# A change to a kernel

A Trainium2 kernel in Tile. Each change is traced through the code before it is run; then its result is given, and at the end why.

## The reference

~~~python
import numpy as np
import jax
import jax.numpy as jnp
def _softmax(x, axis=-1):
    return jax.nn.softmax(x, axis=axis)
def _gelu(x):
    return jax.nn.gelu(x, approximate=True)
def _silu(x):
    return jax.nn.silu(x)
def _sigmoid(x):
    return jax.nn.sigmoid(x)
def _layernorm(x, axis=-1, eps=1e-05):
    m = jnp.mean(x, axis=axis, keepdims=True)
    v = jnp.var(x, axis=axis, keepdims=True)
    return (x - m) / jnp.sqrt(v + eps)
def _scatter_add(tgt, idx, src, axis=0):
    return tgt.at[idx].add(src)
def _segment_sum(src, seg, n):
    return jax.ops.segment_sum(src, seg, n)
kernel_name = 'mk_xattn_seq_d1_seqx_r2_d3dc25'
def setup_inputs(seed: int=0):
    np.random.seed(seed)
    _w = jnp.asarray
    def _rec_inputs():
        import jax
        import jax.numpy as jnp
        _rk = jax.random.key(seed)
        x = -0.0003929 + 0.9999 * jax.random.normal(jax.random.fold_in(_rk, 1), (8, 512, 1024), jnp.float32)
        _lenS = 512 - jax.random.randint(jax.random.fold_in(_rk, 7), (8,), 0, max(1, 512 // 4) + 1, jnp.int32)
        _lenS2 = 512 - jax.random.randint(jax.random.fold_in(_rk, 8), (8,), 0, max(1, 512 // 4) + 1, jnp.int32)
        _ctx_2048P = jax.random.normal(jax.random.fold_in(_rk, 11), (8, 16, 1024), jnp.float32)
        _ctx_2048c = jax.random.dirichlet(jax.random.fold_in(_rk, 511), 0.3 * jnp.ones((16,), jnp.float32), (8, 512))
        _ctx_2048t = jnp.einsum('bsk,bkd->bsd', _ctx_2048c, _ctx_2048P)
        _ctx_2048t = _ctx_2048t * jax.lax.rsqrt(jnp.mean(jnp.square(_ctx_2048t)) + 1e-12) * 0.953939
        ctx_2048 = 2.81802e-05 + 1.00001 * (_ctx_2048t + 0.3 * jax.random.normal(jax.random.fold_in(_rk, 611), (8, 512, 1024), jnp.float32))
        return (x, ctx_2048)
    x, ctx_2048 = _rec_inputs()
    def _L0_xattn_setup():
        import jax, jax.numpy as jnp
        import numpy as np
        B, C1, C2, N = (8, 512, 512, 1024)
        D = C2 // 8
        key = jax.random.key(seed)
        ks = jax.random.split(key, 8)
        s1 = 1.0 / np.sqrt(C1)
        s2 = 1.0 / np.sqrt(C2)
        return {'x1': jax.random.normal(ks[0], (B, C1, N), jnp.float32), 'x2': jax.random.normal(ks[1], (B, C2, N), jnp.float32), 'Wq': jax.random.uniform(ks[2], (D, C1), jnp.float32, -s1, s1), 'bq': jax.random.uniform(ks[3], (D,), jnp.float32, -s1, s1), 'Wk': jax.random.uniform(ks[4], (D, C2), jnp.float32, -s2, s2), 'bk': jax.random.uniform(ks[5], (D,), jnp.float32, -s2, s2), 'Wv': jax.random.uniform(ks[6], (C1, C2), jnp.float32, -s2, s2), 'bv': jax.random.uniform(ks[7], (C1,), jnp.float32, -s2, s2)}
    _L0_xattn_all = _L0_xattn_setup()
    _L0_xattn_in = {k: v for k, v in _L0_xattn_all.items() if k in ('Wq', 'bq', 'Wk', 'bk', 'Wv', 'bv')}
    del _L0_xattn_all
    return {'x': x, 'ctx_2048': ctx_2048, 'L0_xattn_Wq': _L0_xattn_in['Wq'], 'L0_xattn_bq': _L0_xattn_in['bq'], 'L0_xattn_Wk': _L0_xattn_in['Wk'], 'L0_xattn_bk': _L0_xattn_in['bk'], 'L0_xattn_Wv': _L0_xattn_in['Wv'], 'L0_xattn_bv': _L0_xattn_in['bv']}
def reference(x, ctx_2048, L0_xattn_Wq, L0_xattn_bq, L0_xattn_Wk, L0_xattn_bk, L0_xattn_Wv, L0_xattn_bv):
    import jax
    import jax.numpy as jnp
    def _L0_xattn_ref(x1, x2, Wq, bq, Wk, bk, Wv, bv):
        import jax, jax.numpy as jnp
        import numpy as np
        B, C1, C2, N = (8, 512, 512, 1024)
        D = C2 // 8
        q = jnp.einsum('bcn,dc->bnd', x1, Wq) + bq
        k = jnp.einsum('bcn,dc->bdn', x2, Wk) + bk[:, None]
        v = jnp.einsum('bcn,dc->bdn', x2, Wv) + bv[:, None]
        attn = jax.nn.softmax(jnp.einsum('bnd,bdm->bnm', q, k), axis=2)
        attn_out = jnp.einsum('bcm,bnm->bcn', v, attn)
        return attn_out + x1
    x = _L0_xattn_ref(x, ctx_2048, L0_xattn_Wq, L0_xattn_bq, L0_xattn_Wk, L0_xattn_bk, L0_xattn_Wv, L0_xattn_bv)
    return x
_drawn_inputs = setup_inputs
def setup_inputs(seed=0):
    import zlib
    import numpy as np
    out = dict(_drawn_inputs(seed))
    spreads = {}
    factors = {'L0_xattn_bq': 2.746, 'L0_xattn_bk': 8.0}
    for name, (base, spread) in spreads.items():
        noise = np.random.default_rng([zlib.crc32(name.encode()), seed]).standard_normal(out[name].shape)
        drawn = base * np.exp(spread * noise) if base else spread * noise
        out[name] = jnp.asarray(drawn.astype(out[name].dtype))
    for name, factor in factors.items():
        out[name] = (out[name] * factor).astype(out[name].dtype)
    return out
~~~

## The kernel

This version passes the check below. Parts that the changes do not touch are left out, as marked.

~~~python
from contextlib import ExitStack
import concourse.bass as bass
import concourse.tile as tile
from concourse import mybir
from concourse.bass import ts
from concourse.bass_isa import ReduceOp
from concourse._compat import with_exitstack
F32 = mybir.dt.float32
AF = mybir.ActivationFunctionType
ALU = mybir.AluOpType
@with_exitstack
def kernel_body(
    ctx: ExitStack,
    tc: tile.TileContext,
    x1: bass.AP,
    x2: bass.AP,
    x2T: bass.AP,
    wqk: bass.AP,
    bqk: bass.AP,
    wvT: bass.AP,
    bv: bass.AP,
    out: bass.AP,
):
    nc = tc.nc
    P = 128
    B, C, N = x1.shape
    D = wqk.shape[3]
    CT = C // P
    H = 512
    MH = N // P // 2
    WARM = 12
    lo, hi = slice(0, D), slice(D, 2 * D)
    const = ctx.enter_context(tc.tile_pool(name="const", bufs=1))
    sb = ctx.enter_context(tc.tile_pool(name="sb", bufs=1))
    dram = ctx.enter_context(
        tc.tile_pool(name="dram", bufs=2, space=bass.MemoryType.DRAM)
    )
    ps_s = ctx.enter_context(
        tc.tile_pool(name="ps_s", bufs=2, space=bass.MemoryType.PSUM)
    )
    ps_a = ctx.enter_context(
        tc.tile_pool(name="ps_a", bufs=1, space=bass.MemoryType.PSUM)
    )
    wqk_sb = const.tile([P, 2, CT, D], F32, name="wqk_sb")
    bqk_sb = const.tile([P, 2], F32, name="bqk_sb")
    wq_sb, wk_sb = wqk_sb[:, 0], wqk_sb[:, 1]
    bq_sb, bk_sb = bqk_sb[:, 0:1], bqk_sb[:, 1:2]
    bv_sb = const.tile([P, CT], F32, name="bv_sb")
    w = {
        k: const.tile([P, 2, C // 2], F32, name=f"w_{k}")
        for k in ("11", "12", "21", "22", "S1", "S2", "S4")
    }
    def load_values():
# ... lines 54 to 56 left out
    def left_sums(a, *ks):
        for k in ks:
            if k == "S3":
                nc.vector.tensor_tensor(a["21"], a["11"], a["21"], ALU.subtract)
                a["S3"] = a["21"]
            elif k == "S4":
                nc.vector.scalar_tensor_tensor(a[k], a["12"], -1.0, a["S2"], ALU.mult, ALU.subtract)
            else:
                x, y, op = {"S1": ("21", "22", ALU.add), "S2": ("11", "S1", ALU.subtract)}[k]
                nc.vector.tensor_tensor(a[k], a[x], a[y], op)
    def value_sums(*ks):
        for k in ks:
            out, x, y, op = {
                "S1": ("S1", "21", "22", ALU.add),
                "S2": ("S2", "S1", "11", ALU.subtract),
                "S3": ("21", "11", "21", ALU.subtract),
                "S4": ("S4", "12", "S2", ALU.subtract),
            }[k]
            nc.vector.tensor_tensor(w[out], w[x], w[y], op)
        w["S3"] = w["21"]
    class Batch:
        def __init__(self, b):
            self.b = b
            self.a, self.e, self.t, self.y, self.o = {}, {}, {}, {}, {}
            self.mx, self.top, self.den, self.few, self.rden, self.row = {}, {}, {}, {}, {}, {}
            self.tmp, self.bank = {}, {}
            self.inner = {}
    def load_x(s, x):
        s.x = sb.tile([P, CT, N], F32, tag="x", name=f"x_{s.b}_{x.tensor.name}")
        for c in range(CT):
            nc.sync.dma_start(s.x[:, c, :], x[s.b, ts(c, P), :])
    def load_a(s, *ks):
        for k in ks:
            s.a[k] = sb.tile(
                [P, MH, C // 2], F32, tag=f"a{k}", name=f"a{k}_{s.b}", bufs=1 + (k[0] == "2")
            )
            nc.sync.dma_start(s.a[k], x2T[s.b, int(k[0]) - 1, int(k[1]) - 1])
    def sum_a(s, *ks):
        for k in ks:
            if k != "S3":
                s.a[k] = sb.tile([P, MH, C // 2], F32, tag=f"a{k}", name=f"a{k}_{s.b}")
        left_sums(s.a, *ks)
    def begin_s1(s):
        s.a["S1"] = sb.tile([P, MH, C // 2], F32, tag="aS1", name=f"aS1_{s.b}")
# ... lines 101 to 103 left out
    def negate(s, k):
        if k == "S2":
            s.a[k] = sb.tile([P, MH, C // 2], F32, tag="aS2", name=f"aS2_{s.b}")
        else:
            s.a[k] = s.a["21"]
        nc.scalar.mul(s.a[k], s.a["S1" if k == "S2" else "21"], -1.0)
    def add_11(s, k):
        nc.gpsimd.dma_start(s.a[k], x2T[s.b, 0, 0], accum_op=ALU.add)
    def project(s, nm, w_sb, bank=None):
        if bank:
            ps = ps_a.tile([P, H], F32, tag=bank, name=f"ps_{nm}_{s.b}")
        else:
            ps = ps_s.tile([P, 2, H], F32, tag="sc", name=f"ps_{nm}_{s.b}")[:, 0, :]
# ... lines 117 to 126 left out
    def queries(s, bank=None):
        ps = project(s, "q", wq_sb, bank)
        s.q = sb.tile([P, N], F32, tag="q", name=f"q_{s.b}", bufs=2)
        def evict():
            halves = ((0, lo, hi), (1, hi, lo))
            for h, r, o in halves:
                nc.scalar.activation(
                    s.q[r, ts(h, H)], ps[r, :], AF.Identity, bias=bq_sb[r, :]
                )
            for h, r, o in halves:
                nc.sync.dma_start(s.q[o, ts(h, H)], s.q[r, ts(h, H)])
        return evict
    def keys(s, bank=None):
        ps = project(s, "k", wk_sb, bank)
        s.k = sb.tile([P, H], F32, tag="k", name=f"k_{s.b}", bufs=2)
        nc.scalar.activation(s.k, ps, AF.Identity, bias=bk_sb)
    def scores(s, h, i, bank=None):
        if i == 0:
            s.e[h] = sb.tile([P, 2, MH, H], F32, tag=f"e{h}", name=f"e_{s.b}_{h}")
        e = s.e[h]
        if bank:
            whole = None
            ps = [
                ps_a.tile([P, H], F32, tag=f"{bank}{g}", name=f"ps_s{bank}{g}_{s.b}_{h}_{i}")
                for g in range(2)
            ]
        else:
            whole = ps_s.tile([P, 2, H], F32, tag="sc", name=f"ps_s_{s.b}_{h}_{i}")
            ps = [whole[:, g, :] for g in range(2)]
        for g, r in ((0, lo), (1, hi)):
            nc.tensor.matmul(
                ps[g], s.k[r, ts(i, P)], s.q[r, ts(h, H)], start=True, stop=True
            )
        def copy(*halves):
            if bank:
                for g in halves or range(2):
                    nc.scalar.copy(e[:, g, i, :], ps[g])
            else:
                nc.scalar.copy(e[:, :, i, :], whole)
        copy.ps = ps
        return copy
    def fold(s, h, i, kind, op):
        e = s.e[h]
        if i == 1:
            s.mx[h] = sb.tile([P, 2, H], F32, tag="fold", name=f"{kind}_{s.b}_{h}", bufs=2)
        f = s.mx[h]
        nc.vector.tensor_tensor(f, e[:, :, 0, :] if i == 1 else f, e[:, :, i, :], op)
    def folds(s, h, kind, op):
        for i in range(1, MH):
            fold(s, h, i, kind, op)
            yield
# ... lines 178 to 180 left out
    def highest(s, h, halves=True):
        if halves:
            fold_halves(s, h, ALU.max)
        s.top[h] = sb.tile([P, H], F32, tag="top", name=f"top_{s.b}_{h}", bufs=2)
        nc.gpsimd.partition_all_reduce(s.top[h], s.mx[h][:, 0, :], P, ReduceOp.max)
    def total(s, h):
        fold_halves(s, h, ALU.add)
        s.den[h] = sb.tile([P, H], F32, tag="den", name=f"den_{s.b}_{h}", bufs=2)
        nc.gpsimd.partition_all_reduce(s.den[h], s.mx[h][:, 0, :], P, ReduceOp.add)
        s.few[h] = sb.tile([P, H // P], F32, tag="few", name=f"few_{s.b}_{h}", bufs=2)
        nc.gpsimd.dma_start(
            s.few[h], s.den[h][0:1, :].rearrange("o (p f) -> o p f", p=P)
        )
    def invert(s, h):
        nc.vector.reciprocal(s.few[h], s.few[h])
        s.row[h] = row = dram.tile([1, H], F32, tag="row", name=f"row_{s.b}_{h}")
# ... lines 197 to 200 left out
    def shares(s, h):
        invert(s, h)
        spread(s, h)
    def first_exponentials(s, g, i):
        e = s.e[0][:, g, i, :]
        nc.vector.tensor_tensor(e, e, s.top[0], ALU.subtract)
        nc.scalar.activation(e, e, AF.Exp)
    def lower(s, h, i):
        e = s.e[h][:, :, i, :]
        top = s.top[h].unsqueeze(1).to_broadcast([P, 2, H])
        nc.vector.tensor_tensor(e, e, top, ALU.subtract)
    def lowers(s, h, of, to):
        for i in range(of, to):
            lower(s, h, i)
            yield
    def exponential(s, h, i):
        e = s.e[h][:, :, i, :]
        nc.scalar.activation(e, e, AF.Exp)
    def exponentials(s, h, i):
        lower(s, h, i)
        exponential(s, h, i)
    def right_sums(t, k):
        x, y = {"T1": ("12", "11"), "T2": ("T1", "22"), "T3": ("22", "12"), "T4": ("21", "T2")}[k]
        nc.vector.tensor_tensor(t[k], t[x], t[y], ALU.add if k == "T4" else ALU.subtract)
    def open_t(s):
        for n in ("T1", "T2"):
            s.t[n] = sb.tile([P, MH, H], F32, tag=f"e{n}", name=f"e{n}_{s.b}")
        e0, e1 = s.e[0], s.e[1]
        s.t |= {"11": e0[:, 0], "12": e1[:, 0], "21": e0[:, 1], "22": e1[:, 1]}
        s.t["T3"] = s.t["12"]
    def sum_t4(s):
        s.t["T4"] = t4 = sb.tile([P, MH, H], F32, tag="eT4", name=f"eT4_{s.b}")
        if s.b == 0:
            sum_e(s, "T4")
            return
        for i in (0, 2):
            nc.scalar.copy(t4[:, i : i + 2, :], s.t["21"][:, i : i + 2, :])
        for i in (0, 2):
            nc.gpsimd.dma_start(t4[:, i : i + 2, :], s.t["T2"][:, i : i + 2, :], accum_op=ALU.add)
    def sum_t3(s, i):
        t3 = s.t["T3"][:, i : i + 2, :]
        nc.scalar.mul(t3, t3, -1.0)
        nc.gpsimd.dma_start(t3, s.t["22"][:, i : i + 2, :], accum_op=ALU.add)
    def copy_u1(s, j):
        if j == 0:
            s.tmp[1] = sb.tile([P, 2, H], F32, tag="yT1", name=f"uy1_{s.b}")
        nc.scalar.copy(s.tmp[1][:, j, :], s.bank["a", j])
    def sum_e(s, *ks):
        order = [(k, i) for i in (0, 2) for k in ks]
        for k, i in order if s.b == 0 else sorted(order):
            right_sums({n: v[:, i : i + 2, :] for n, v in s.t.items()}, k)
    def sum_y(s, k):
        y = s.y
        if k == "T2":
            for n in ("T1", "T2", "T4"):
                y[n] = sb.tile([P, 2, H], F32, tag=f"y{n}", name=f"y{n}_{s.b}")
            nc.vector.tensor_tensor(y["T2"], y["11"], y["T3"], ALU.add)
        else:
            nc.vector.tensor_tensor(y[k], y["22" if k == "T1" else "21"], y["T2"], ALU.subtract)
    def iter_t4(s):
        sum_y(s, "T4")
        yield
    HALVES = left, right = slice(0, H // 2), slice(H // 2, H)
    MULT = {
        1: ("11", "11", "a", True),
        2: ("12", "21", "c", True),
        6: ("S2", "T2", "a", False),
        7: ("S3", "T3", "c", True),
        5: ("S1", "T1", "a", False),
        3: ("S4", "22", "a", False),
        4: ("22", "T4", "c", False),
    }
    def o_bank(s, bank):
        return {"a": "c", "c": "a"}.get(bank, bank) if s.b == B - 1 else bank
    def multiply(s, stage, i, left, right, n_k, last=False, hook=None, rows=range(2)):
        ka, kb, bank, opens = MULT[i]
        if stage == "o":
            bank = o_bank(s, bank)
            if i == 2:
                bank, opens = "p", False
        for j in rows:
            if opens:
                s.bank[bank, j] = ps_a.tile(
                    [P, H], F32, tag=f"{bank}{j}", name=f"ps_{stage}{bank}{j}_{s.b}_{i}"
                )
            ps = s.bank[bank, j]
            for n in HALVES if last and j else (slice(0, H),):
                for k in range(n_k):
                    nc.tensor.matmul(
                        ps[:, n],
                        left[ka][:, k, ts(j, P)],
                        right[kb][:, k, n],
                        start=opens and k == 0,
                        stop=i in (2, 3, 4) and k == n_k - 1,
                        skip_group_check=True,
                    )
            if i in (1, 6, 5):
                if j == 0:
                    s.tmp[i] = sb.tile([P, 2, H], F32, tag=f"u{i}", name=f"u{stage}{i}_{s.b}")
                nc.scalar.copy(s.tmp[i][:, j, :], ps)
                if hook and j == 0:
                    hook()
    def multiply_o1(s):
        for j in range(2):
            s.bank["p", j] = ps = ps_s.tile([P, 2, H], F32, tag="sc", name=f"ps_o1{j}_{s.b}")[:, 0, :]
# ... lines 306 to 310 left out
            s.bank[bank, j] = a = ps_a.tile([P, H], F32, tag=f"{bank}{j}", name=f"ps_o{bank}{j}_{s.b}_1")
            nc.scalar.copy(a, ps)
    LEFT = (
# ... lines 314 to 317 left out
    )
    def weave(*streams):
        streams = list(streams)
        while streams:
            for stream in list(streams):
                if next(stream, "end") == "end":
                    streams.remove(stream)
    def left_stream(s, i, x, tag):
        v = {f"{p + 1}{q + 1}": x[:, ts(q, MH // 2), ts(p, P)] for p in range(2) for q in range(2)}
        sums = sb.tile([P, 4, MH // 2, P], F32, tag=tag, name=f"aI{i}_{s.b}")
        s.inner[i] = v
        for z, (k, x, y, op) in enumerate(LEFT):
            v[k] = sums[:, z]
            nc.vector.tensor_tensor(v[k], v[x], v[y], op)
            yield
    def inner_left(s, i, x, tag):
        weave(left_stream(s, i, x, tag))
    def right_stream(s, i, x, *tags):
        half = x.shape[1] // 2
        v = {f"{q + 1}{r + 1}": x[:, ts(q, half), ts(r, H // 2)] for q in range(2) for r in range(2)}
        last = 4 // len(tags)
        shape = [P, last, half, H // 2]
        sums = [sb.tile(shape, F32, tag=t, name=f"eI{i}{t}_{s.b}") for t in tags]
        both, t2, t4 = sums[0][:, 0:2], sums[-1][:, last - 2], sums[-1][:, last - 1]
        part = x.rearrange("p (q k) (r n) -> p q k r n", q=2, r=2)
        nc.vector.tensor_tensor(
            both, part[:, :, :, 1, :], part[:, 0].rearrange("p k r n -> p r k n"), ALU.subtract
        )
        s.inner[i, "t"] = v | {"T1": both[:, 0], "T3": both[:, 1], "T2": t2, "T4": t4}
        yield
        nc.vector.tensor_tensor(t2, both[:, 0], v["22"], ALU.subtract)
        yield
        nc.vector.tensor_tensor(t4, v["21"], t2, ALU.add)
        yield
    def inner_right(s, i, x, *tags):
        weave(right_stream(s, i, x, *tags))
    def inner_product(s, i, z, ps, opens, *copies):
        ka, kb, _, _ = MULT[z]
        n_k = s.inner[i][ka].shape[1]
        for k in range(n_k):
            nc.tensor.matmul(
                ps,
                s.inner[i][ka][:, k, :],
                s.inner[i, "t"][kb][:, k, :],
                start=opens and k == 0,
                stop=z in (2, 3, 4) and k == n_k - 1,
                skip_group_check=True,
            )
        for copy in copies:
            nc.scalar.copy(copy, ps)
    def inner_parts(s, i):
        ks = ("third", "chain") if i in (2, 7) else ("chain", "third")
        of = {k: ps_s.tile([P, 2, H], F32, tag="sc", name=f"ps_i{i}{k}_{s.b}")[:, 0, left] for k in ks}
        return of["chain"], of["third"]
    def left_values(k):
        x = w[k]
        v = {f"{p + 1}{q + 1}": x[:, q : q + 1, ts(p, P)] for p in range(2) for q in range(2)}
        sums = const.tile([P, 4, 1, P], F32, name=f"w_I{k}")
        for z, (k, x, y, op) in enumerate(LEFT):
            v[k] = sums[:, z]
            nc.vector.tensor_tensor(v[k], v[x], v[y], op)
        return v
    def multiply_57(s):
        s.inner["o7"] = inner_w["o7"]
        on, fresh = o_bank(s, "a"), o_bank(s, "c")
        bank = [ps_a.tile([P, H], F32, tag=f"{fresh}{j}", name=f"ps_o{fresh}{j}_{s.b}_7") for j in range(2)]
        s.bank[fresh, 0], s.bank[fresh, 1] = b0, b1 = bank
        chain, third = inner_parts(s, "o7")
        v = sb.tile([P, 2, H], F32, tag="aI3", name=f"vo7_{s.b}")[:, 0, left]
        s.tmp[5] = sb.tile([P, 2, H], F32, tag="u5", name=f"uo5_{s.b}")
        def plain(i, j, *ks, parts=(slice(0, H),)):
            ps, (ka, kb) = s.bank[on, j], (("S1", "T1"), ("S4", "22"))[i == 3]
            for n in parts:
                for k in ks:
                    nc.tensor.matmul(
                        ps[:, n],
                        w[ka][:, k, ts(j, P)],
                        s.y[kb][:, k, n],
                        start=False,
                        stop=i == 3 and k == 1,
                        skip_group_check=True,
                    )
            if i == 5 and 1 in ks:
                nc.scalar.copy(s.tmp[5][:, j, :], ps)
        plain(5, 0, 0, 1)
        inner_product(s, "o7", 1, chain, True, b0[:, left])
        inner_product(s, "o7", 7, third, True, v)
        plain(5, 1, 0)
        inner_product(s, "o7", 6, chain, False, b1[:, left])
        inner_product(s, "o7", 2, b0[:, left], False)
        plain(5, 1, 1)
        inner_product(s, "o7", 5, chain, False, b0[:, right])
        inner_product(s, "o7", 4, b1[:, left], False)
        nc.scalar.copy(b1[:, right], chain)
        plain(3, 0, 0)
        inner_product(s, "o7", 3, b0[:, right], False)
        plain(3, 0, 1)
        if s.b < B - 1:
            plain(3, 1, 0, 1)
        def rest():
            plain(3, 1, 0, 1, parts=HALVES)
        def complete():
            b = b1.rearrange("p (a n) -> p a n", a=2)
            nc.vector.tensor_tensor(b, b, v.unsqueeze(1).to_broadcast([P, 2, H // 2]), ALU.add)
        return complete, rest
    def multiply_seeded(s, i, v_tag, hooks={}, bank=None):
        bank = bank or MULT[i][2]
        def fresh(j):
            s.bank[bank, j] = ps = ps_a.tile(
                [P, H], F32, tag=f"{bank}{j}", name=f"ps_y{bank}{j}_{s.b}_{i}"
            )
            return ps
        b0 = fresh(0)
        chain, third = inner_parts(s, i)
        v = sb.tile([P, 2, H], F32, tag=v_tag, name=f"v{i}_{s.b}")[:, 0, left]
        def step(z, ps, opens, out=None, of=None):
            inner_product(s, i, z, ps, opens)
            if out is not None:
                nc.scalar.copy(out, of)
            if z in hooks:
                hooks[z]()
        step(1, chain, True, b0[:, left], chain)
        step(7, third, True, v, third)
        b1 = fresh(1)
        step(6, chain, False, b1[:, left], chain)
        step(2, b0[:, left], False)
        step(5, chain, False, b0[:, right], chain)
        step(4, b1[:, left], False, b1[:, right], chain)
        step(3, b0[:, right], False)
        def complete():
            b = b1.rearrange("p (a n) -> p a n", a=2)
            nc.vector.tensor_tensor(b, b, v.unsqueeze(1).to_broadcast([P, 2, H // 2]), ALU.add)
        return complete
    def multiply_onto(s, i, d_tag, v_tag, hooks={}):
        bank = MULT[i][2]
        b0, b1 = (s.bank[bank, j] for j in range(2))
        chain, third = inner_parts(s, i)
        d = sb.tile([P, 2, 2, H // 2], F32, tag=d_tag, name=f"d{i}_{s.b}", bufs=1 + (d_tag == "a21"))
        v = sb.tile([P, 2, H], F32, tag=v_tag, name=f"v{i}_{s.b}")[:, 0, left]
        steps = {
            1: (chain, True, d[:, 0, 0, :]),
            7: (third, True, v),
            6: (chain, False, d[:, 1, 0, :]),
            2: (b0[:, left], False),
            5: (chain, False, d[:, 0, 1, :], d[:, 1, 1, :]),
            4: (b1[:, left], False),
            3: (b0[:, right], False),
        }
        for z in (1, 7, 6, 2, 5, 4, 3):
            inner_product(s, i, z, *steps[z])
            if z in hooks:
                hooks[z]()
        def complete():
            both = v.unsqueeze(1).to_broadcast([P, 2, H // 2])
            nc.vector.tensor_tensor(d[:, 1], d[:, 1], both, ALU.add)
        return d.rearrange("p j a n -> p j (a n)"), complete
    def multiply_4(s, hooks={}):
        d, complete = multiply_onto(s, 4, "u5", "r", hooks)
        complete()
        nc.vector.tensor_tensor(s.tmp[6], s.tmp[6], d, ALU.add)
    def join_67(s):
        nc.vector.tensor_tensor(s.tmp[6], s.tmp[6], s.tmp[7], ALU.add)
    def copy_7(s, j):
        if j == 0:
            s.tmp[7] = sb.tile([P, 2, H], F32, tag="u1", name=f"uy7_{s.b}")
        nc.scalar.copy(s.tmp[7][:, j, :], s.bank["c", j])
    def evict_t3(s):
        s.y["T3"] = y = sb.tile([P, 2, H], F32, tag="y12", name=f"yT3_{s.b}")
        for j in range(2):
            nc.vector.tensor_tensor(
                y[:, j, :], s.bank["c" if s.b else "a", j], s.tmp[7][:, j, :], ALU.add
            )
    def scale_y(s, *ks):
        for k in ks:
            rden = s.rden[k in ("T3", "22")].unsqueeze(1).to_broadcast([P, 2, H])
            nc.vector.tensor_tensor(s.y[k], s.y[k], rden, ALU.mult)
    RESULT = {"11": ("c", 1), "22": ("c", 5), "12": ("a", None), "21": ("c", 6)}
    def evict_y(s, k):
        bank, add = RESULT[k]
        if s.b and k == "22" or s.b == B - 1 and k == "21":
            bank, add = "a", 6
        s.y[k] = y = sb.tile([P, 2, H], F32, tag=f"y{k}", name=f"y{k}_{s.b}")
        for j in range(2):
            nc.vector.tensor_tensor(y[:, j, :], s.bank[bank, j], s.tmp[add][:, j, :], ALU.add)
    def block(s, k, x):
        r, h = int(k[0]) - 1, int(k[1]) - 1
        return x[s.b, 2 * r * P : 2 * (r + 1) * P, ts(h, H)].rearrange("(t p) n -> p t n", p=P)
    def add_x1(s, k):
        nc.gpsimd.dma_start(s.tmp[RESULT[k][1]], block(s, k, x1), accum_op=ALU.add)
    def evict_o(s, k):
        bank, add = RESULT[k] if k != "11" else ("p", None)
        bank = o_bank(s, bank)
        r, h = int(k[0]) - 1, int(k[1]) - 1
        def bias(j):
            return bv_sb[:, 2 * r + j : 2 * r + j + 1]
        if s.b == B - 1 and k == "11":
            o = s.x[:, 0:2, ts(h, H)]
            for j in range(2):
                nc.vector.scalar_tensor_tensor(
                    o[:, j, :], s.bank[bank, j], bias(j), o[:, j, :], ALU.add, ALU.add
                )
                nc.sync.dma_start(out[s.b, ts(j, P), ts(h, H)], o[:, j, :])
            return
        if s.b == B - 1 and add is None:
            for j, n, engine in (
                (0, slice(0, H), nc.sync), (1, left, nc.scalar), (1, right, nc.sync)
            ):
                o = s.x[:, 2 * r + j, ts(h, H)][:, n]
                nc.vector.scalar_tensor_tensor(
                    o, s.bank[bank, j][:, n], bias(j), o, ALU.add, ALU.add
                )
                engine.dma_start(out[s.b, ts(2 * r + j, P), ts(h, H)][:, n], o)
            return
        if s.b == B - 1:
            o = s.x[:, 2 * r : 2 * r + 2, ts(h, H)]
            for j in range(2):
                nc.vector.scalar_tensor_tensor(
                    o[:, j, :], s.bank[bank, j], bias(j), o[:, j, :], ALU.add, ALU.add
                )
            for j in range(2):
                nc.vector.tensor_tensor(o[:, j, :], o[:, j, :], s.tmp[add][:, j, :], ALU.add)
                nc.sync.dma_start(out[s.b, ts(2 * r + j, P), ts(h, H)], o[:, j, :])
            return
        if add is None:
            o = sb.tile([P, 2, H], F32, tag="u1" if k == "11" else "r", name=f"r{k}_{s.b}")
            for j in range(2):
                nc.scalar.activation(o[:, j, :], s.bank[bank, j], AF.Identity, bias=bias(j))
        else:
            u = s.tmp[add]
            o = sb.tile([P, 2, H], F32, tag="y12", name=f"o{k}_{s.b}") if k == "21" else u
            for j in range(2):
                nc.vector.scalar_tensor_tensor(
                    o[:, j, :], s.bank[bank, j], bias(j), u[:, j, :], ALU.add, ALU.add
                )
        if k != "21":
            nc.gpsimd.dma_start(o, block(s, k, x1), accum_op=ALU.add)
        nc.sync.dma_start(block(s, k, out), o)
    def add_tile(s, h, i):
        nc.gpsimd.dma_start(s.mx[h], s.e[h][:, :, i, :], accum_op=ALU.add)
    def copy_first(s, h):
        s.mx[h] = sb.tile([P, 2, H], F32, tag="fold", name=f"sum_{s.b}_{h}", bufs=2)
        nc.scalar.copy(s.mx[h], s.e[h][:, :, 0, :])
    def sums(s, h):
        for i in range(1, MH):
            fold(s, h, i, "sum", ALU.add)
        total(s, h)
    def head_queries(s, x_sb, h, bank=None):
        if bank:
            ps = ps_a.tile([P, H], F32, tag=bank, name=f"ps_q_{s.b}_{h}")
        else:
            ps = ps_s.tile([P, 2, H], F32, tag="sc", name=f"ps_q_{s.b}_{h}")[:, 0, :]
        def add(*tiles):
            for c in tiles:
                for r in (lo, hi):
                    nc.tensor.matmul(
                        ps[r, :], wq_sb[:, c, :], x_sb[:, c, ts(h, H)], start=(c == 0), stop=(c == CT - 1)
                    )
            if c == CT - 1:
                nc.scalar.activation(s.q[:, ts(h, H)], ps, AF.Identity, bias=bq_sb)
        return add
    def head_keys(s, n, bank):
        ps = ps_a.tile([P, H], F32, tag=bank, name=f"ps_k{bank}_{s.b}")
        def add(*tiles):
            for c in tiles:
                for h, r in ((0, lo), (1, hi)):
                    nc.tensor.matmul(
                        ps[r, n], wk_sb[:, c, :], s.x[:, c, ts(h, H)][:, n], start=(c == 0), stop=(c == CT - 1)
                    )
            if c == CT - 1:
                nc.scalar.activation(s.k[:, n], ps[:, n], AF.Identity, bias=bk_sb)
        return add
    def head(s):
        s.q = sb.tile([P, N], F32, tag="q", name=f"q_{s.b}", bufs=2)
        s.k = sb.tile([P, H], F32, tag="k", name=f"k_{s.b}", bufs=2)
        x1_sb = sb.tile([P, CT, N], F32, tag="x", name="x1_head")
        x2_sb = sb.tile([P, 2, MH, H], F32, tag="e1", name="x2_head")
# ... lines 594 to 602 left out
        warm = const.tile([P, P], F32, name="warm")
        nc.vector.memset(warm, 0.0)
        ps = ps_a.tile([P, H], F32, tag="a0", name="ps_warm")
        for _ in range(WARM):
# ... lines 607 to 621 left out
        tiles = range(CT)
        head_queries(s, x1_sb, 0, "c1")(*tiles)
        head_keys(s, left, "c0")(*tiles)
        more_keys = head_keys(s, right, "a0")
        more_keys(0)
        s.mx[0] = f = sb.tile([P, 2, H], F32, tag="fold", name=f"max_{s.b}_0", bufs=2)
# ... lines 628 to 631 left out
        fold_halves(s, 0, ALU.max)
        more_keys(*tiles[1:])
        copies[1]()
        more_queries = head_queries(s, x1_sb, 1)
        more_queries(0)
        for i, bank in ((2, "a"), (3, "c")):
            copy = scores(s, 0, i, bank)
            for g in range(2):
                nc.vector.tensor_tensor(f[:, 0, :], f[:, 0, :], copy.ps[g], ALU.max)
            copy()
        highest(s, 0, halves=False)
        sum_a(s, "S1", "S2")
        more_queries(*tiles[1:])
        load_x(states[1], x1)
        copies = [scores(s, 1, 0), scores(s, 1, 1), scores(s, 1, 2, "c")]
        for g in range(2):
            for i in range(MH):
                first_exponentials(s, g, i)
        for copy in copies:
            copy()
        fold(s, 0, 1, "sum", ALU.add)
        fold(s, 0, 2, "sum", ALU.add)
        fold(s, 1, 1, "max", ALU.max)
        fold(s, 0, 3, "sum", ALU.add)
    def head_second(s, n):
        scores(s, 1, 3)()
        for i in range(2, MH):
            fold(s, 1, i, "max", ALU.max)
        queries(n)()
        load_x(n, x2)
        highest(s, 1)
        sum_a(s, "S3", "S4")
        for i in range(MH):
            exponentials(s, 1, i)
    def scores_and(n, h, i_bank, bank, project):
        for i in range(MH):
            scores(n, h, i, bank if i == i_bank else None)()
        return project()
    def nothing():
        pass
    def period(s, n, nn, nnn):
        late = s.b >= 1
        five = late and nn is not None
        def first(i, rows=range(2)):
            multiply(s, "y", i, s.a, s.t, MH, rows=rows)
        def second(i):
            if i == 1:
                multiply_o1(s)
            else:
                multiply(s, "o", i, w, s.y, 2, n is None and i == 3)
        def next_queries():
            evict = queries(nn, "c0")
            load_x(nn, x2)
            if five:
                return evict
            evict()
        def next_keys():
            keys(nn)
            if nnn:
                load_x(nnn, x1)
        def scores_0():
            then = scores_and(n, 0, 1 if nn else 2, "c", next_queries if nn else nothing)
            if nn is None:
                first(6, (1,))
            for i in range(1, MH):
                fold(n, 0, i, "max", ALU.max)
            highest(n, 0)
            return then
        def add_exponential(i):
            exponential(n, 0, i)
            add_tile(n, 0, i)
        def first_sum():
            copy_first(n, 0)
            add_tile(n, 0, 1)
        open_t(s)
        if s.b == 0:
            first(1)
            head_second(s, n)
            sum_e(s, "T1", "T2")
            total(s, 0)
            load_a(n, "11")
            first(2)
            evict_y(s, "11")
            keys(n)
            load_x(nn, x1)
            sum_t4(s)
            sums(s, 1)
            shares(s, 0)
            sum_e(s, "T3")
            load_a(n, "21", "22")
            first(6)
            scores_0()
            inner_left(s, 4, s.a["22"], "a12")
            inner_right(s, 4, s.t["T4"], "eT2")
            inner_left(s, 3, s.a["S4"], "aI3")
            shares(s, 1)
            first(5)
            inner_right(s, 3, s.t["22"], "eT1")
            for i in range(MH):
                lower(n, 0, i)
            first(7)
            copy_7(s, 0)
            copy_7(s, 1)
            complete_3 = multiply_seeded(s, 3, "r")
            complete_3()
            evict_t3(s)
            evict_y(s, "22")
            scale_y(s, "11", "T3", "22")
        else:
            complete_1 = multiply_seeded(s, 1, "y11")
            sum_e(s, "T1", "T2")
            complete_1()
            sums_5 = left_stream(s, 5, s.a["S1"], "i2"), right_stream(s, 5, s.t["T1"], "y21", "u1")
            if n:
                weave(folds(s, 1, "sum", ALU.add), left_stream(s, 7, s.a["S3"], "yT4"))
                total(s, 1)
                invert(s, 0)
            else:
                weave(folds(s, 1, "sum", ALU.add), left_stream(s, 7, s.a["S3"], "yT4"))
                weave(*sums_5)
            complete_2 = multiply_seeded(
                s, 2, "y22", {5: lambda: copy_u1(s, 0), 4: lambda: copy_u1(s, 1)}
            )
            sum_t3(s, 0)
            sum_t3(s, 2)
            if n is None:
                total(s, 1)
            complete_2()
            evict_y(s, "11")
            sum_t4(s)
            first(6, (0,) if n and nn is None else range(2))
            if n:
                weave(*sums_5)
            if n:
                sum_a(s, "S4")
                evict_q = scores_0()
                spread(s, 0)
                shares(s, 1)
            if n:
                weave(right_stream(s, 7, s.t["T3"], "yT1", "yT2"), left_stream(s, 3, s.a["S4"], "aI3"))
            else:
                sum_a(s, "S4")
                weave(right_stream(s, 7, s.t["T3"], "yT1", "yT2"), left_stream(s, 3, s.a["S4"], "aI3"))
                invert(s, 0)
                spread(s, 0)
            complete_5 = multiply_seeded(
                s, 5, "r", {6: evict_q} if five else {}, "a"
            )
            complete_5()
            if n is None:
                shares(s, 1)
# ... lines 783 to 806 left out
        if n:
# ... lines 808 to 814 left out
            else:
                scores(n, 1, 0)()
                scores(n, 1, 1)()
                third = scores(n, 1, 2, "a")
                third(0)
                scores(n, 1, 3)()
                third(1)
            if s.b == 0:
                exponential(n, 0, 0)
            elif nn:
                first_sum()
            end_s1(n)
            if nn:
                next_keys()
        if late and n:
            weave(left_stream(s, 4, s.a["22"], "a12"), right_stream(s, 4, s.t["T4"], "eT2"))
        if late:
            scale_y(s, "11", "T3", "22")
        sum_y(s, "T2")
        if s.b == 0:
            sum_y(s, "T1")
        if five:
            weave(folds(n, 1, "max", ALU.max))
        if s.b == 0:
            value_sums("S1", "S2")
            for i in range(1, MH):
                fold(n, 1, i, "max", ALU.max)
            highest(n, 1)
        hooks = {}
        if s.b == 0:
            hooks = {6: lambda: exponential(n, 0, 1), 5: lambda: exponential(n, 0, 2)}
        elif n:
            hooks = {6: lambda: add_exponential(2), 5: lambda: exponential(n, 0, 3)}
            if nn is None:
                hooks[7] = first_sum
        if s.b == 0:
            multiply_4(s, hooks)
        else:
            complete_4 = multiply_seeded(s, 4, "r", hooks, "c" if n else "a")
            if five:
                highest(n, 1)
            complete_4()
        if late and n:
            negate(n, "S3")
        if n:
            load_a(n, "12")
        if nn:
            load_a(nn, "21", "22")
        evict_y(s, "21")
        if n is None:
            sum_y(s, "T1")
        if five:
            add_tile(n, 0, 3)
            add_11(n, "S3")
        scale_y(s, "21")
        if late and n:
            sum_y(s, "T1")
        if five:
            weave(iter_t4(s), right_stream(s, "o7", s.y["T3"], "eT1"))
        else:
            sum_y(s, "T4")
        if n is None:
            inner_right(s, "o7", s.y["T3"], "eT1")
        if late and n and not five:
            weave(folds(n, 1, "max", ALU.max), right_stream(s, "o7", s.y["T3"], "eT1"))
            highest(n, 1)
            add_11(n, "S3")
        second(1)
        if s.b == 0:
            copy_first(n, 0)
            exponential(n, 0, 3)
            add_tile(n, 0, 1)
            add_tile(n, 0, 2)
            value_sums("S3", "S4")
            inner_w["o7"] = left_values("21")
        second(6)
        if n:
            add_x1(s, "21")
        if s.b == 0:
            negate(n, "S3")
            add_11(n, "S3")
        if s.b == 0:
            exponentials(n, 1, 0)
            exponentials(n, 1, 1)
        second(2)
        evict_o(s, "11")
        if n:
            if not five:
                add_tile(n, 0, 3)
            inner_left(n, 1, n.a["11"], "i2")
        if late:
            complete_7, rest = multiply_57(s)
        else:
            second(5)
        if n:
            for i in range(2 if s.b == 0 else 0, MH):
                exponentials(n, 1, i)
        if late:
            complete_7()
        else:
            second(7)
        if n:
            negate(n, "S2")
            add_11(n, "S2")
        evict_o(s, "22")
        if n:
            weave(
                right_stream(n, 1, n.e[0][:, 0], "yT1", "yT2"), left_stream(n, 2, n.a["12"], "aS4")
            )
            inner_right(n, 2, n.e[0][:, 1], "eT4")
            if s.b == 0:
                second(3)
            evict_o(s, "12")
            second(4)
            total(n, 0)
            evict_o(s, "21")
        else:
# ... lines 932 to 941 left out
_OUT = (8, 512, 1024)
def kernel(x, ctx_2048, L0_xattn_Wq, L0_xattn_bq, L0_xattn_Wk, L0_xattn_bk, L0_xattn_Wv, L0_xattn_bv):
# ... lines 944 to 958 left out
    for name, a in laid.items():
        a = _np.ascontiguousarray(a)
        arrays[f"in_{name}_dram"] = a
        args.append(nc.dram_tensor(f"in_{name}_dram", a.shape, mybir.dt.from_np(a.dtype), kind="ExternalInput").ap())
    args.append(nc.dram_tensor("out_0_dram", _OUT, F32, kind="ExternalOutput").ap())
# ... lines 964 to 968 left out
~~~

## The check

Each version is built for the chip and then run in the instruction-level simulator with its race detector on. The run must end, and the outputs must be finite and agree with the reference within bounds. A version can fail by a data race, a semaphore race, a deadlock, NaN or inf, wrong values, a read of memory that it has not written, or a refusal by the build. The simulator fills memory that was never written with NaN and refuses most reads of bytes that still belong to an earlier tile. Tile gives a tile its slot at its first write; tiles of one tag take their slots in the order in which the code first writes them, while other ready work may be reordered; a deadlock over slots is found when the kernel is built.

## Change 1, to the kernel above

~~~diff
--- before.py
+++ after.py
@@ -60,7 +60,7 @@
                 nc.vector.tensor_tensor(a["21"], a["11"], a["21"], ALU.subtract)
                 a["S3"] = a["21"]
             elif k == "S4":
-                nc.vector.scalar_tensor_tensor(a[k], a["12"], -1.0, a["S2"], ALU.mult, ALU.subtract)
+                nc.vector.tensor_tensor(a[k], a["12"], a["S2"], ALU.add)
             else:
                 x, y, op = {"S1": ("21", "22", ALU.add), "S2": ("11", "S1", ALU.subtract)}[k]
                 nc.vector.tensor_tensor(a[k], a[x], a[y], op)
@@ -228,13 +228,12 @@
         e0, e1 = s.e[0], s.e[1]
         s.t |= {"11": e0[:, 0], "12": e1[:, 0], "21": e0[:, 1], "22": e1[:, 1]}
         s.t["T3"] = s.t["12"]
-    def sum_t4(s):
+    def copy_t4(s):
         s.t["T4"] = t4 = sb.tile([P, MH, H], F32, tag="eT4", name=f"eT4_{s.b}")
-        if s.b == 0:
-            sum_e(s, "T4")
-            return
         for i in (0, 2):
             nc.scalar.copy(t4[:, i : i + 2, :], s.t["21"][:, i : i + 2, :])
+    def add_t4(s):
+        t4 = s.t["T4"]
         for i in (0, 2):
             nc.gpsimd.dma_start(t4[:, i : i + 2, :], s.t["T2"][:, i : i + 2, :], accum_op=ALU.add)
     def sum_t3(s, i):
@@ -249,6 +248,35 @@
         order = [(k, i) for i in (0, 2) for k in ks]
         for k, i in order if s.b == 0 else sorted(order):
             right_sums({n: v[:, i : i + 2, :] for n, v in s.t.items()}, k)
+    def half_sums(s, i, *ks):
+        for k in ks:
+            right_sums({n: v[:, i : i + 2, :] for n, v in s.t.items()}, k)
+    def parts_6(s, k0):
+        if k0 == 0:
+            for j in range(2):
+                s.bank["a", j] = s.bank["a", j]
+        for j in range(2):
+            ps = s.bank["a", j]
+            for k in (k0, k0 + 1):
+                nc.tensor.matmul(
+                    ps, s.a["S2"][:, k, ts(j, P)], s.t["T2"][:, k, :], start=False, stop=False, skip_group_check=True
+                )
+            if k0:
+                if j == 0:
+                    s.tmp[6] = sb.tile([P, 2, H], F32, tag="u6", name=f"uy6_{s.b}")
+                nc.scalar.copy(s.tmp[6][:, j, :], ps)
+    def keys_parts(s):
+        ps = ps_s.tile([P, 2, H], F32, tag="sc", name=f"ps_k_{s.b}")[:, 0, :]
+        s.k = sb.tile([P, H], F32, tag="k", name=f"k_{s.b}", bufs=2)
+        def add(*tiles):
+            for c in tiles:
+                for h, r in ((0, lo), (1, hi)):
+                    nc.tensor.matmul(
+                        ps[r, :], wk_sb[:, c, :], s.x[:, c, ts(h, H)], start=(c == 0), stop=(c == CT - 1)
+                    )
+            if c == CT - 1:
+                nc.scalar.activation(s.k, ps, AF.Identity, bias=bk_sb)
+        return add
     def sum_y(s, k):
         y = s.y
         if k == "T2":
@@ -448,33 +476,6 @@
             b = b1.rearrange("p (a n) -> p a n", a=2)
             nc.vector.tensor_tensor(b, b, v.unsqueeze(1).to_broadcast([P, 2, H // 2]), ALU.add)
         return complete
-    def multiply_onto(s, i, d_tag, v_tag, hooks={}):
-        bank = MULT[i][2]
-        b0, b1 = (s.bank[bank, j] for j in range(2))
-        chain, third = inner_parts(s, i)
-        d = sb.tile([P, 2, 2, H // 2], F32, tag=d_tag, name=f"d{i}_{s.b}", bufs=1 + (d_tag == "a21"))
-        v = sb.tile([P, 2, H], F32, tag=v_tag, name=f"v{i}_{s.b}")[:, 0, left]
-        steps = {
-            1: (chain, True, d[:, 0, 0, :]),
-            7: (third, True, v),
-            6: (chain, False, d[:, 1, 0, :]),
-            2: (b0[:, left], False),
-            5: (chain, False, d[:, 0, 1, :], d[:, 1, 1, :]),
-            4: (b1[:, left], False),
-            3: (b0[:, right], False),
-        }
-        for z in (1, 7, 6, 2, 5, 4, 3):
-            inner_product(s, i, z, *steps[z])
-            if z in hooks:
-                hooks[z]()
-        def complete():
-            both = v.unsqueeze(1).to_broadcast([P, 2, H // 2])
-            nc.vector.tensor_tensor(d[:, 1], d[:, 1], both, ALU.add)
-        return d.rearrange("p j a n -> p j (a n)"), complete
-    def multiply_4(s, hooks={}):
-        d, complete = multiply_onto(s, 4, "u5", "r", hooks)
-        complete()
-        nc.vector.tensor_tensor(s.tmp[6], s.tmp[6], d, ALU.add)
     def join_67(s):
         nc.vector.tensor_tensor(s.tmp[6], s.tmp[6], s.tmp[7], ALU.add)
     def copy_7(s, j):
@@ -485,7 +486,7 @@
         s.y["T3"] = y = sb.tile([P, 2, H], F32, tag="y12", name=f"yT3_{s.b}")
         for j in range(2):
             nc.vector.tensor_tensor(
-                y[:, j, :], s.bank["c" if s.b else "a", j], s.tmp[7][:, j, :], ALU.add
+                y[:, j, :], s.tmp[7][:, j, :], s.bank["c", j], ALU.subtract
             )
     def scale_y(s, *ks):
         for k in ks:
@@ -494,7 +495,7 @@
     RESULT = {"11": ("c", 1), "22": ("c", 5), "12": ("a", None), "21": ("c", 6)}
     def evict_y(s, k):
         bank, add = RESULT[k]
-        if s.b and k == "22" or s.b == B - 1 and k == "21":
+        if k == "22" or s.b == B - 1 and k == "21":
             bank, add = "a", 6
         s.y[k] = y = sb.tile([P, 2, H], F32, tag=f"y{k}", name=f"y{k}_{s.b}")
         for j in range(2):
@@ -652,16 +653,16 @@
         fold(s, 0, 1, "sum", ALU.add)
         fold(s, 0, 2, "sum", ALU.add)
         fold(s, 1, 1, "max", ALU.max)
-        fold(s, 0, 3, "sum", ALU.add)
     def head_second(s, n):
         scores(s, 1, 3)()
-        for i in range(2, MH):
-            fold(s, 1, i, "max", ALU.max)
+        fold(s, 1, 2, "max", ALU.max)
+        value_sums("S1", "S2")
+        fold(s, 1, 3, "max", ALU.max)
         queries(n)()
         load_x(n, x2)
         highest(s, 1)
-        sum_a(s, "S3", "S4")
-        for i in range(MH):
+        weave(left_stream(s, 5, s.a["S1"], "i2"))
+        for i in range(MH - 1):
             exponentials(s, 1, i)
     def scores_and(n, h, i_bank, bank, project):
         for i in range(MH):
@@ -693,9 +694,10 @@
             then = scores_and(n, 0, 1 if nn else 2, "c", next_queries if nn else nothing)
             if nn is None:
                 first(6, (1,))
-            for i in range(1, MH):
-                fold(n, 0, i, "max", ALU.max)
-            highest(n, 0)
+            if s.b:
+                for i in range(1, MH):
+                    fold(n, 0, i, "max", ALU.max)
+                highest(n, 0)
             return then
         def add_exponential(i):
             exponential(n, 0, i)
@@ -705,37 +707,56 @@
             add_tile(n, 0, 1)
         open_t(s)
         if s.b == 0:
-            first(1)
+            multiply(s, "y", 1, s.a, s.t, MH, hook=lambda: negate(s, "S3"))
+            add_11(s, "S3")
             head_second(s, n)
-            sum_e(s, "T1", "T2")
-            total(s, 0)
+            half_sums(s, 0, "T1", "T2")
+            exponentials(s, 1, MH - 1)
+            fold(s, 0, 3, "sum", ALU.add)
+            s.a["S4"] = sb.tile([P, MH, C // 2], F32, tag="aS4", name=f"aS4_{s.b}")
+            nc.scalar.copy(s.a["S4"], s.a["S2"])
+            nc.gpsimd.dma_start(s.a["S4"], x2T[s.b, 0, 1], accum_op=ALU.add)
+            copy_t4(s)
+            half_sums(s, 2, "T1", "T2")
             load_a(n, "11")
             first(2)
+            total(s, 0)
             evict_y(s, "11")
-            keys(n)
+            more_keys = keys_parts(n)
+            more_keys(0, 1)
+            parts_6(s, 0)
+            more_keys(2, 3)
             load_x(nn, x1)
-            sum_t4(s)
-            sums(s, 1)
+            parts_6(s, 2)
+            for i in range(1, MH):
+                fold(s, 1, i, "sum", ALU.add)
+            total(s, 1)
+            sum_e(s, "T3")
+            weave(right_stream(s, 5, s.t["T1"], "y21", "u5"))
+            add_t4(s)
+            load_a(n, "21", "22")
+            scores_0()
             shares(s, 0)
-            sum_e(s, "T3")
-            load_a(n, "21", "22")
-            first(6)
-            scores_0()
-            inner_left(s, 4, s.a["22"], "a12")
-            inner_right(s, 4, s.t["T4"], "eT2")
-            inner_left(s, 3, s.a["S4"], "aI3")
+            weave(left_stream(s, 7, s.a["S3"], "yT4"), right_stream(s, 7, s.t["T3"], "yT1", "yT2"))
+            complete_5 = multiply_seeded(s, 5, "r")
+            weave(left_stream(s, 3, s.a["S4"], "aI3"), right_stream(s, 3, s.t["22"], "eT1"))
+            complete_5()
+            complete_7 = multiply_seeded(s, 7, "y12")
+            fold(n, 0, 1, "max", ALU.max)
+            fold(n, 0, 2, "max", ALU.max)
+            complete_7()
+            copy_7(s, 0)
+            fold(n, 0, 3, "max", ALU.max)
+            highest(n, 0)
             shares(s, 1)
-            first(5)
-            inner_right(s, 3, s.t["22"], "eT1")
-            for i in range(MH):
-                lower(n, 0, i)
-            first(7)
-            copy_7(s, 0)
-            copy_7(s, 1)
-            complete_3 = multiply_seeded(s, 3, "r")
+            complete_3 = multiply_seeded(s, 3, "r", {7: lambda: copy_7(s, 1)}, "c")
+            join_67(s)
+            evict_y(s, "22")
+            lower(n, 0, 0)
+            lower(n, 0, 1)
             complete_3()
             evict_t3(s)
-            evict_y(s, "22")
+            weave(left_stream(s, 4, s.a["22"], "a12"), right_stream(s, 4, s.t["T4"], "eT2"))
             scale_y(s, "11", "T3", "22")
         else:
             complete_1 = multiply_seeded(s, 1, "y11")
@@ -758,7 +779,8 @@
                 total(s, 1)
             complete_2()
             evict_y(s, "11")
-            sum_t4(s)
+            copy_t4(s)
+            add_t4(s)
             first(6, (0,) if n and nn is None else range(2))
             if n:
                 weave(*sums_5)
@@ -835,25 +857,17 @@
             sum_y(s, "T1")
         if five:
             weave(folds(n, 1, "max", ALU.max))
-        if s.b == 0:
-            value_sums("S1", "S2")
-            for i in range(1, MH):
-                fold(n, 1, i, "max", ALU.max)
-            highest(n, 1)
         hooks = {}
         if s.b == 0:
-            hooks = {6: lambda: exponential(n, 0, 1), 5: lambda: exponential(n, 0, 2)}
+            hooks = {6: lambda: exponential(n, 0, 1), 4: lambda: copy_first(n, 0)}
         elif n:
             hooks = {6: lambda: add_exponential(2), 5: lambda: exponential(n, 0, 3)}
             if nn is None:
                 hooks[7] = first_sum
-        if s.b == 0:
-            multiply_4(s, hooks)
-        else:
-            complete_4 = multiply_seeded(s, 4, "r", hooks, "c" if n else "a")
-            if five:
-                highest(n, 1)
-            complete_4()
+        complete_4 = multiply_seeded(s, 4, "r", hooks, "c" if n else "a")
+        if five:
+            highest(n, 1)
+        complete_4()
         if late and n:
             negate(n, "S3")
         if n:
@@ -867,11 +881,14 @@
             add_tile(n, 0, 3)
             add_11(n, "S3")
         scale_y(s, "21")
+        if s.b == 0:
+            add_tile(n, 0, 1)
+            sum_y(s, "T4")
         if late and n:
             sum_y(s, "T1")
         if five:
             weave(iter_t4(s), right_stream(s, "o7", s.y["T3"], "eT1"))
-        else:
+        elif s.b:
             sum_y(s, "T4")
         if n is None:
             inner_right(s, "o7", s.y["T3"], "eT1")
@@ -881,10 +898,11 @@
             add_11(n, "S3")
         second(1)
         if s.b == 0:
-            copy_first(n, 0)
-            exponential(n, 0, 3)
-            add_tile(n, 0, 1)
+            exponentials(n, 0, 2)
+            exponentials(n, 0, 3)
             add_tile(n, 0, 2)
+            weave(folds(n, 1, "max", ALU.max))
+            highest(n, 1)
             value_sums("S3", "S4")
             inner_w["o7"] = left_values("21")
         second(6)
@@ -894,20 +912,24 @@
             negate(n, "S3")
             add_11(n, "S3")
         if s.b == 0:
-            exponentials(n, 1, 0)
-            exponentials(n, 1, 1)
+            lower(n, 1, 0)
+            lower(n, 1, 1)
         second(2)
         evict_o(s, "11")
         if n:
             if not five:
                 add_tile(n, 0, 3)
-            inner_left(n, 1, n.a["11"], "i2")
+            if late:
+                inner_left(n, 1, n.a["11"], "i2")
         if late:
             complete_7, rest = multiply_57(s)
         else:
             second(5)
+        if s.b == 0:
+            exponential(n, 1, 0)
+            exponential(n, 1, 1)
         if n:
-            for i in range(2 if s.b == 0 else 0, MH):
+            for i in range(MH) if s.b else (2,):
                 exponentials(n, 1, i)
         if late:
             complete_7()
@@ -917,6 +939,9 @@
             negate(n, "S2")
             add_11(n, "S2")
         evict_o(s, "22")
+        if s.b == 0:
+            exponentials(n, 1, 3)
+            inner_left(n, 1, n.a["11"], "i2")
         if n:
             weave(
                 right_stream(n, 1, n.e[0][:, 0], "yT1", "yT2"), left_stream(n, 2, n.a["12"], "aS4")
~~~

### Trace

1. Hunks in order.
- `left_sums` "S4": becomes `a12 + aS2`, the sign flipped; tag aS4.
- `sum_t4` split into `copy_t4` (ScalarE, tag eT4) and `add_t4` (accumulating DMA).
- New `half_sums`, `parts_6` (banks a0, a1, tag u6), `keys_parts` (tags sc, k).
- `multiply_onto`, `multiply_4` removed.
- `evict_t3`: `tmp[7] - bank c` for every batch.
- `evict_y`: "22" takes bank a and `tmp[6]` for batch 0 too.
- `head`, `head_second`: fold 3 of the sum moved out, `value_sums("S1","S2")` moved in, `left_stream` 5 on i2, `sum_a(s,"S3","S4")` dropped.
- `scores_0`: max folds skipped for batch 0.
- Batch 0 period rewritten: products 5, 7, 3 seeded; tags y21, u5, yT4, yT1, yT2, aI3, eT1, r, y12, u1, a12, eT2.
- Late branch: `copy_t4`, `add_t4`.
- Product 4 seeded for batch 0 in bank c; new hooks.
- Exponentials, folds and `inner_left(n,1,...)` of batch 1 moved.

2. Lines left out include fold_halves, head, kernel, load_values, multiply_o1, project, spread, LEFT, end_s1, and lines 783 to 814, which hold late products 7 and 3.

3. Is the S4 sign consistent? In `left_sums` S2 = a11 − S1, the negated textbook S2. Old S4 = −a12 − S2, the negated textbook S4; new S4 = a12 + S2, the textbook S4. Batch 0 forms the same: copy of `s.a["S2"]`, then accumulate `x2T[s.b, 0, 1]`, which `load_a` maps to key "12". Product 3 flips sign. Old `evict_t3` gave bank + `tmp[7]`, new gives `tmp[7]` − bank c. For late batches the bank was already c, so the two flips cancel, provided bank c holds product 3 alone, as the seeded form gives.

4. Batch 0 algebra, with Mi the products as coded. `first(1)` opens a: M1, copied to `tmp[1]`. `first(2)` opens c: M2; y11 = M2 + M1. `parts_6(s,0)` and `(s,2)` add k = 0..3 with `start=False` onto a0, a1, whose bits M1 left set; `more_keys` uses the sc pool, so no `start=True` touches them. `tmp[6]` = M1+M6. Seeded 5 takes `MULT[5][2]` = a, fresh: M5. Seeded 7 in c: `tmp[7]` = M7; `join_67`: `tmp[6]` = M1+M6+M7; y22 = a + `tmp[6]` = M1+M6+M7+M5. Old: bank c (M7) + `tmp[5]` (M1+M6+M5). Equal. Old T3 = M3 + M7; new M7 − (−M3). Equal. y21 by RESULT ("c", 6): M4 + M1+M6+M7; old: c (M7) + `tmp[6]` + d (M4). Equal again.

5. Do the seeded banks accumulate onto the ScalarE copies? `step(2, b0[:, left], False)` adds only where the written bit is set; the Trainium skill, "PSUM — Partial Sum Buffer", states that ScalarE writes leave the bits alone and a flagged first matmul clears the whole bank on its quadrants. Bank a before seeded 5: last writers M1 and `parts_6`, all 512 columns, 128 partitions, set. Bank c before seeded 7: `scores` i=1 writes c0, c1 whole; then `queries(nn,"c0")` through `project`, left out, the same sequence that precedes late seeded use of c; its `ps[r, :]` reads show full rows for lo and hi. Seeded 3 and 4 follow matmuls without `start`, so the bits are unchanged.

6. S3 for batch 0. The hook `negate(s,"S3")` scales a21 in place and `add_11` adds `x2T[0,0,0]`: a11 − a21. The earlier reader of a21 is `sum_a(s,"S1","S2")` in `head`, traced before. Product 2 of stage y reads a12 and e21, not a21.

7. Exponentials of batch 0. h=1: i = 0,1,2 in `head_second`, `half_sums(s,0,...)` reads rows 0:2 only, i=3 follows, then `half_sums(s,2,...)`. `copy_t4` reads e0[:,1], finished in `head`. `add_t4` comes after both T2 halves. `sum_e(s,"T3")` overwrites e1[:,0] after the three sum folds and after T1. `total(s,0)`: `fold` uses `s.mx[0]`, rebound at i=1 to the sum tile; fold 3 precedes it.

8. Batch 1 softmax in period 0. h=0: lower 0, 1 after `highest(n,0)`; exponential 0; hook 6 exponential 1; hook 4 `copy_first` (order 1,7,6,2,5,4,3); `add_tile` 1; `exponentials` 2, 3; `add_tile` 2; `add_tile` 3 under `not five`. Each row lowered once, exponentiated once, summed once. h=1: folds and `highest(n,1)`, lower 0, 1, exponential 0, 1, then 2, then 3; `if five` keeps the earlier `highest` off. Complete. `inner_left(n,1,...)` is still traced before period 1 reads `inner[1]`.

9. Slot cycles, tag by tag; a new tile needs every reader of the one it replaces traced earlier or independent.
- fold, 2 slots: max00, sum00, max01, sum01, max10, sum10, max11. sum01 needs max01 or sum00 free: max01's reader `highest(s,1)` is earlier. max10 follows both totals. max11 takes max10's slot while sum10 waits for `add_tile` 3. Never three live.
- e0: batch 1 writes in `scores_0`; readers of batch 0's e0 (M1, M2, T1, `copy_t4`, fold 3) are all earlier.
- e1: read by `right_stream` 7 and 3, and directly by seeded 7 and 3 through `v`; batch 1's scores for h=1 come afterwards.
- eT1: `right_stream(s,3,...,"eT1")` is traced after `multiply_seeded(s,5)`, the last reader of T1. eT2: readers `parts_6`, `add_t4` earlier.
- r: v5, v3, v4, each `complete` traced before the next seeded call.
- y12: v7 read by `complete_7`, before `evict_t3`.
- u1: `tmp[1]` read by `evict_y("11")`; `copy_7(s,0)` later.
- y21, u5, i2: held by product 5's sums until its matmuls; next users come later. yT1, yT2, yT4: product 7's sums, freed before `sum_y("T2")`.
- a21, 2 slots: batch 0, batch 1; batch 2's load follows seeded 7. a11: batch 0's readers M1 and S2 precede `load_a(n,"11")`; a12: M2 precedes `left_stream` 4.
- c1: hook 7 copies `s.bank["c",1]` before `fresh(1)` rebinds it; `copy_7(s,0)` precedes `fresh(0)`. The ScalarE copy into the new c1 is traced after that read.
- a0, a1: `third` scores come after `evict_y("22")`.
- sc, 2 slots: the keys tile is open only across `parts_6`, which uses ps_a. x: `load_x(nn, x1)` follows `more_keys(2,3)`.
No cycle appears.

10. Space and shapes. `right_stream` 5 with two tags: [P,2,2,256] fp32 = 4096 B, equal to [P,2,512] of y21 and u5. `left_stream` sums [P,4,2,128] = 4096 B on i2, yT4, aI3. aS4 [P,4,256] as before. i2 is used by late batches already. No tag is new or larger.

11. Legality and neighbours. `evict_t3` has one PSUM input, now as in1, fp32, partition 0; one is allowed. Accumulating DMAs issue from `nc.gpsimd`, each on a tile whose other accesses Tile tracks. `keys_parts` writes partitions 0:64 and 64:128 as column tiles, separate quadrants, so each `start` clears only its own. `value_sums("S1","S2")` now reads w in `head_second`; the call of `load_values` is left out, and no printed line in period 0 makes it, so it lies outside the shown period code.

12. Weighing. No certain fault was found: the algebra matches, bits are set, slots release in order. The riskiest new access is seeded product 3 reopening bank c while M7 is read out, closed by `{7: lambda: copy_7(s, 1)}` running before `b1 = fresh(1)`. Remaining doubt: the unseen position of `load_values` (an unwritten read), unseen late uses of product 3, a slot cycle through unseen lines. A pass is forecast.

Verdict before the run: it passes the check (chance of passing: 69 in 100).

### Result

The version passed the check. It also gave the right result on a Trainium2 chip.

## Why change 1 passed

A near version gave wrong values:

~~~text
output 0 (8, 512, 1024): relative error 7.289e-02 (under 2e-2 is asked for); farthest at (0, 204, 571): 2.5827090740203857 for -1.0636725425720215
~~~

From that version to this one:

~~~diff
--- before.py
+++ after.py
@@ -61,5 +61,5 @@
                 a["S3"] = a["21"]
             elif k == "S4":
-                nc.vector.scalar_tensor_tensor(a[k], a["12"], -1.0, a["S2"], ALU.mult, ALU.subtract)
+                nc.vector.tensor_tensor(a[k], a["12"], a["S2"], ALU.add)
             else:
                 x, y, op = {"S1": ("21", "22", ALU.add), "S2": ("11", "S1", ALU.subtract)}[k]
@@ -487,5 +487,5 @@
         for j in range(2):
             nc.vector.tensor_tensor(
-                y[:, j, :], s.bank["c", j], s.tmp[7][:, j, :], ALU.add
+                y[:, j, :], s.tmp[7][:, j, :], s.bank["c", j], ALU.subtract
             )
     def scale_y(s, *ks):
@@ -715,5 +715,5 @@
             fold(s, 0, 3, "sum", ALU.add)
             s.a["S4"] = sb.tile([P, MH, C // 2], F32, tag="aS4", name=f"aS4_{s.b}")
-            nc.scalar.mul(s.a["S4"], s.a["S2"], -1.0)
+            nc.scalar.copy(s.a["S4"], s.a["S2"])
             nc.gpsimd.dma_start(s.a["S4"], x2T[s.b, 0, 1], accum_op=ALU.add)
             copy_t4(s)
~~~

The case turns on one sign rule, taken from the code: every producer of `s.a["S4"]` must match the operation in `evict_t3`. With S2 = a11 − S1, either S4 = −a12 − S2 goes with `ALU.add`, as in the original kernel, where batch 0 also used `sum_a(s, "S3", "S4")`, or S4 = a12 + S2 goes with `tmp[7]` − bank c.

The change builds batch 0's S4 with `dma_start(s.a["S4"], x2T[s.b, 0, 1], accum_op=ALU.add)`, which contributes +a12. `nc.scalar.copy(s.a["S4"], s.a["S2"])` therefore gives a12 + S2. `left_sums` now forms the same sum for later batches, and `ALU.subtract` in `evict_t3` undoes the flip, so `y["T3"]` = y22 − y12 as before.

The near version kept the old `left_sums` and `ALU.add`, but seeded batch 0 with `nc.scalar.mul(..., -1.0)`. That gives a12 − S2 where −a12 − S2 was needed, off by 2·a12. A wrong T3 acts as a wrong y12, which reaches output columns 512 to 1023 of batch 0. The farthest point, (0, 204, 571), lies there; the relative error was 7.289e-02. Its later batches were likely right; the message does not list them.

The trace in hindsight. One detail of step 4 is false: in the old `multiply_onto`, `d` held only part of M4, since inner products 2, 4 and 3 were accumulated onto `b0` and `b1` of bank c on top of M7. The total for y21 is as step 4 states. Steps 3 and 4 decided it: they matched "copy of `s.a["S2"]`, then accumulate" to the new `left_sums` and to the subtraction in `evict_t3`. The 4096 B sizes of step 10 recount correctly. Step 12 named the reopening of bank c as riskiest; the near version broke on the S4 sign instead.

Resting on left-out lines or a guess: step 2 (where late products 7 and 3 sit), step 3 (late bank c holding product 3 alone), step 5 (`project` writing c0), step 9 (the branch holding `third`), step 11 (`load_values`). The pass settles the three doubts of step 12, and the chip run gave the right result.

To carry over. When a Strassen-style operand sum moves from a VectorE op to a copy plus an add-accumulating DMA, write out the sign of each term. Compare it with every other producer of that sum and with the add or subtract that consumes its product.
